# A change to a kernel

A Trainium2 kernel in Tile for eight cores. Each change is traced through the code before it is run; then its result is given, and at the end why.

## The inputs

From the reference program:

~~~python
kernel_name = 'mk_macaron_d2_jaxref_r8_ade980'
~~~

The reference program's inputs, by name, type and shape, before any split over the cores:

~~~text
L0_attn_x: bfloat16 [4, 512, 256]
L0_attn_Wq: bfloat16 [256, 256]
L0_attn_Wk: bfloat16 [256, 16]
L0_attn_Wv: bfloat16 [256, 16]
L0_attn_Wo: bfloat16 [256, 256]
L0_ffn_gate_w: bfloat16 [8, 256]
L0_ffn_gate_bias: bfloat16 [8]
L0_ffn_shared_gw: bfloat16 [704, 256]
L0_ffn_shared_dw: bfloat16 [256, 352]
L0_ffn_up_w: bfloat16 [8, 352, 256]
L0_ffn_down_w: bfloat16 [8, 256, 176]
L1_attn_in_proj_w: bfloat16 [1280, 256]
L1_attn_dt_in_proj_w: bfloat16 [128, 256]
L1_attn_dt_proj_w: bfloat16 [512, 128]
L1_attn_dt_proj_b: bfloat16 [512]
L1_attn_conv_w: bfloat16 [512, 4]
L1_attn_conv_b: bfloat16 [512]
L1_attn_A_log: bfloat16 [512, 16]
L1_attn_D: bfloat16 [512]
L1_attn_out_proj_w: bfloat16 [256, 512]
L1_ffn_gate_w: bfloat16 [64, 256]
L1_ffn_gu_w: bfloat16 [64, 128, 256]
L1_ffn_dp_w: bfloat16 [64, 256, 64]
L1_ffn_sh_gate_w: bfloat16 [64, 256]
L1_ffn_sh_up_w: bfloat16 [64, 256]
L1_ffn_sh_down_w: bfloat16 [256, 64]
L1_ffn_sh_gate1_w: bfloat16 [1, 256]
~~~

## The kernel

This version passes the check below. Parts that the changes do not touch are left out, as marked.

~~~python
import numpy as np
import ml_dtypes
import concourse.tile as tile
import concourse.bass as bass
from concourse import mybir
AF = mybir.ActivationFunctionType
OP = mybir.AluOpType
AX = mybir.AxisListType
F32 = mybir.dt.float32
BF = mybir.dt.bfloat16
FH = mybir.dt.float16
CORES = ("core_a", "core_b", "hbm")
GROUPS = [list(range(8))]
P = 128
NEG = -1e30
def input_shard_spec():
    return {
        "L0_attn_x": (("core_a", "core_b"), None, None),
        "L1_ffn_gu_w": (CORES, None, None),
        "L1_ffn_dp_w": (CORES, None, None),
    }
def _mask_tables():
    own = {0: (0, 3), 1: (1, 2)}
    qi = np.arange(P)[:, None]
    ki = np.arange(P)[None, :]
    def blk(qb, kb):
        if kb < qb:
            return np.zeros((P, P), np.float32)
        if kb > qb:
            return np.full((P, P), NEG, np.float32)
        return np.where(ki > qi, NEG, 0.0).astype(np.float32)
# ... lines 32 to 35 left out
        m1.append(np.concatenate(rows, axis=1))
        cols = [blk(lo, 0).T, blk(lo, 1).T, blk(hi, 3).T, blk(hi, 2).T]
        m2.append(np.concatenate(cols, axis=1))
    return (np.stack(m1).astype(ml_dtypes.bfloat16), np.stack(m2).astype(ml_dtypes.bfloat16))
def kernel(tc, ins, outs):
# ... lines 41 to 58 left out
    half = pid % 2
# ... lines 60 to 65 left out
    ):
        ncm = tc.sbuf_pool(name="nat", bufs=1)
        N = ncm.__enter__()
        cnt = [0]
        def evac(dst, src):
            cnt[0] += 1
            if cnt[0] % 2:
                v.tensor_copy(dst, src)
            else:
                s.copy(dst, src)
        def cload(shape, dtype, src, name, eng=None, pool=None):
            x = (pool or C).tile(shape, dtype, name=name)
            (eng or nc.sync).dma_start(out=x[:], in_=src)
            return x
        ident = cload([P, P], BF, id_d[:, :], "ident_sb")
        xb = C.tile([P, 2, 256], BF, name="xb")
# ... lines 82 to 84 left out
        identh = C.tile([P, P], FH, name="identh")
# ... lines 86 to 88 left out
        gbias = C.tile([P, 8], BF, name="gbias")
        nc.sync.dma_start(out=gbias[:], in_=ins["L0_ffn_gate_bias"][:].partition_broadcast(P))
        up0n = N.tile([P, 22, 256], BF, name="up0n")
# ... lines 92 to 96 left out
        sg0n = N.tile([P, 6, 256], BF, name="sg0n")
        sgw = ins["L0_ffn_shared_gw"]
        for yg in range(2):
            nc.sync.dma_start(
                out=sg0n[:, yg * 3 : yg * 3 + 2, :],
                in_=sgw[yg * 352 : yg * 352 + 256, :].rearrange("(t p) c -> p t c", p=P),
            )
            nc.sync.dma_start(out=sg0n[0:96, yg * 3 + 2, :], in_=sgw[yg * 352 + 256 : yg * 352 + 352, :])
        dn0n = N.tile([P, 2, 8, 176], BF, name="dn0n")
        for cc in range(2):
            nc.sync.dma_start(
                out=dn0n[:, cc, :, :],
                in_=ins["L0_ffn_down_w"][:, cc * 128 : (cc + 1) * 128, :].rearrange("e p h -> p e h"),
            )
        sd0n = cload([P, 2, 352], BF, ins["L0_ffn_shared_dw"].rearrange("(a p) h -> p a h", p=P), "sd0n", pool=N)
        gu1n = N.tile([P, 8, 256], BF, name="gu1n")
        for e in range(8):
            nc.scalar.dma_start(
                out=gu1n[e * 16 : (e + 1) * 16, :, :],
                in_=ins["L1_ffn_gu_w"][e].rearrange("(t i) c -> i t c", i=16),
            )
        dp1n = N.tile([P, 2, 8, 64], BF, name="dp1n")
        for cc in range(2):
            nc.scalar.dma_start(
                out=dp1n[:, cc, :, :],
                in_=ins["L1_ffn_dp_w"][:, cc * 128 : (cc + 1) * 128, :].rearrange("e p h -> p e h"),
            )
        sh1n = N.tile([P, 256], BF, name="sh1n")
        nc.scalar.dma_start(out=sh1n[0:64, :], in_=ins["L1_ffn_sh_gate_w"][:, :])
        nc.scalar.dma_start(out=sh1n[64:128, :], in_=ins["L1_ffn_sh_up_w"][:, :])
        shd1n = cload([P, 2, 64], BF, ins["L1_ffn_sh_down_w"].rearrange("(a p) h -> p a h", p=P), "shd1n", nc.scalar, pool=N)
        g1n = N.tile([P, 256], BF, name="g1n")
        nc.scalar.dma_start(out=g1n[0:64, :], in_=ins["L1_ffn_gate_w"][:, :])
        nc.scalar.dma_start(out=g1n[64:65, :], in_=ins["L1_ffn_sh_gate1_w"][:, :])
        wqn = cload([P, 2, 256], BF, ins["L0_attn_Wq"].rearrange("(a p) o -> p a o", p=P), "wqn")
        wkn = cload([P, 2, 16], BF, ins["L0_attn_Wk"].rearrange("(a p) o -> p a o", p=P), "wkn")
        wvn = cload([P, 2, 16], BF, ins["L0_attn_Wv"].rearrange("(a p) o -> p a o", p=P), "wvn")
        won = cload([P, 2, 256], BF, ins["L0_attn_Wo"].rearrange("(a p) o -> p a o", p=P), "won")
        mq = C.tile([P, 768], BF, name="mq")
        nc.sync.dma_start(out=mq[:], in_=m1_d[bass.ds(half, 1), :, :].rearrange("a p f -> p (a f)"))
        mk = C.tile([P, 4, 128], BF, name="mk")
        nc.sync.dma_start(out=mk[:], in_=m2_d[bass.ds(half, 1), :, :].rearrange("a p (b f) -> p (a b) f", b=4))
        losel = cload([P, 4], F32, nq_d[:, :], "losel_sb")
        kone = cload([P, 1], F32, kb_d[:, :], "kone_sb")
        inw = ins["L1_attn_in_proj_w"]
        zn = N.tile([P, 2, 256], BF, name="zn")
        cn = N.tile([P, 2, 256], BF, name="cn")
        xn_w = N.tile([P, 2, 256], BF, name="xn_w")
        bn = N.tile([64, 256], BF, name="bn")
        dtpn = N.tile([P, 2, 128], BF, name="dtpn")
        par = N.tile([P, 2, 24], BF, name="par")
        for m in range(2):
            for gg in range(4):
                ps = slice(gg * 32, gg * 32 + 32)
                off = half * 256 + (gg * 64 + m * 32)
                g.dma_start(out=zn[ps, m, :], in_=inw[bass.ds(off, 32), :])
                g.dma_start(out=cn[ps, m, :], in_=inw[bass.ds(off + 768, 32), :])
                for r in range(2):
                    g.dma_start(
                        out=xn_w[gg * 32 + r * 16 : gg * 32 + r * 16 + 16, m, :],
                        in_=inw[bass.ds(half * 64 + (512 + gg * 16), 16), :],
                    )
                g.dma_start(out=dtpn[ps, m, :], in_=ins["L1_attn_dt_proj_w"][bass.ds(off, 32), :])
                g.dma_start(out=par[ps, m, 0:4], in_=ins["L1_attn_conv_w"][bass.ds(off, 32), :])
                g.dma_start(out=par[ps, m, 4:5], in_=ins["L1_attn_conv_b"][bass.ds(off, 32)].unsqueeze(1))
                g.dma_start(out=par[ps, m, 5:6], in_=ins["L1_attn_dt_proj_b"][bass.ds(off, 32)].unsqueeze(1))
                g.dma_start(out=par[ps, m, 6:7], in_=ins["L1_attn_D"][bass.ds(off, 32)].unsqueeze(1))
                g.dma_start(out=par[ps, m, 8:24], in_=ins["L1_attn_A_log"][bass.ds(off, 32), :])
        g.dma_start(out=bn[:], in_=inw[bass.ds(half * 64 + 640, 64), :])
        dtin = cload([P, 256], BF, ins["L1_attn_dt_in_proj_w"][:, :], "dtin", nc.gpsimd, pool=N)
        opn = N.tile([P, 2, 2, 256], BF, name="opn")
        for w in range(2):
            off = half * 256 if w == 0 else 256 - half * 256
            g.dma_start(
                out=opn[:, w, :, :],
                in_=ins["L1_attn_out_proj_w"][:, bass.ds(off, 256)].rearrange("(a p) o -> p a o", p=P),
            )
        sb_np = np.zeros((64, 16, P), np.float32)
        sc_np = np.zeros((P, 16, P), np.float32)
        for n in range(16):
            for q in range(P):
                sb_np[q // 32 * 16 + n, n, q] = 1.0
                sc_np[q // 16 * 16 + n, n, q] = 1.0
        selB_d = nc.inline_tensor(sb_np.astype(ml_dtypes.bfloat16), name="selB")
        selC_d = nc.inline_tensor(sc_np.astype(ml_dtypes.bfloat16), name="selC")
        selB = cload([64, 16, P], BF, selB_d[:, :, :], "selB_sb", nc.gpsimd)
        selC = cload([P, 16, P], BF, selC_d[:, :, :], "selC_sb", nc.gpsimd)
        def transposes(items, dst, cols=P):
            n = len(items)
            i = 0
            while i < n:
                k = min(8, n - i)
                dt_ = items[i].dtype
                ps = TP.tile([P, 8, P], dt_, name="tpb")
                pr = items[i].free_size()
                for j in range(k):
                    t.transpose(ps[0:pr, j, 0:cols], items[i + j], (ident if dt_ == BF else identh)[0:cols, 0:cols])
                evac(dst[:, i : i + k, :], ps[0:pr, 0:k, 0:cols])
                i += k
        xr = [C.tile([P, 256], F32, name=f"xr{h}") for h in range(2)]
        for h in range(2):
            v.tensor_copy(xr[h][:], xb[:, h, :])
        mhalf = C.tile([P, 1], F32, name="mhalf")
        g.memset(mhalf[:], -0.5)
        def ln(h, fp32):
            st = W.tile([P, 6], F32, name="st")
            mv = W.tile([P, 2], F32, name="mv")
            rs = W.tile([P, 1], F32, name="rs")
            v.bn_stats(st[:], xr[h][:])
            v.bn_aggr(mv[:], st[:])
            v.tensor_scalar(rs[:], mv[:, 1:2], 1e-5, None, OP.add)
            g.tensor_tensor(rs[:], rs[:], mhalf[:], OP.pow)
            xn = W.tile([P, 256], F32 if fp32 else FH, name="xn32" if fp32 else "xnb")
            v.tensor_scalar(xn[:], xr[h][:], mv[:, 0:1], rs[:], OP.subtract, OP.mult)
            return xn
        def ln_t32(tag):
            xT = W.tile([P, 2, 256], FH, name="xT")
            xT32 = W.tile([P, 2, 256], F32, name="xT32")
            for h in range(2):
                xn = ln(h, True)
                ps = MM.tile([P, 2, 128], F32, name="mm")
                for k in range(2):
                    t.transpose(ps[:, k, :], xn[:, k * 128 : (k + 1) * 128], ident32[:])
                v.tensor_copy(xT[:, :, h * 128 : (h + 1) * 128], ps[:])
                s.copy(xT32[:, :, h * 128 : (h + 1) * 128], ps[:])
            return xT, xT32
        def ln_t(dst):
            for h in range(2):
                xn = ln(h, False)
                ps = TP.tile([P, 8, P], FH, name="tpb")
                for k in range(2):
                    t.transpose(ps[:, k, :], xn[:, k * 128 : (k + 1) * 128], identh[:])
                evac(dst[:, :, h * 128 : (h + 1) * 128], ps[:, 0:2, :])
        g0T = C.tile([P, 2, 8], F32, name="g0T")
        transposes([g0n[:, k * 128 : (k + 1) * 128] for k in range(2)], g0T[:], cols=8)
        g1T = C.tile([P, 2, 65], F32, name="g1T")
        up0T = C.tile([P, 44, P], BF, name="up0T")
        sg0T = C.tile([P, 12, P], BF, name="sg0T")
        dn0T = C.tile([P, 22, P], BF, name="dn0T")
        sd0T = C.tile([P, 6, P], BF, name="sd0T")
        order = []
        for T in range(11):
            order += [T, 11 + T]
        up_pos = {}
        items = []
        for i, tt in enumerate(order):
            up_pos[tt] = i
            items += [up0n[:, tt, k * 128 : (k + 1) * 128] for k in range(2)]
        transposes(items, up0T[:])
        transposes([sg0n[:, a, k * 128 : (k + 1) * 128] for a in (0, 1, 3, 4) for k in range(2)], sg0T[:, 0:8, :])
        transposes([sg0n[0:96, a, k * 128 : (k + 1) * 128] for a in (2, 5) for k in range(2)], sg0T[:, 8:12, 0:96], cols=96)
        dn0r = N.tile([P, 2, 11, 8, 16], BF, name="dn0r")
        for cc in range(2):
            g.tensor_copy(dn0r[:, cc, :, :, :], dn0n[:, cc, :, :].rearrange("p e (t i) -> p t e i", i=16))
        transposes(
            [dn0r[:, cc, T, :, :].rearrange("p e i -> p (e i)") for T in range(11) for cc in range(2)], dn0T[:]
        )
        transposes([sd0n[:, cc, T * 128 : (T + 1) * 128] for T in range(2) for cc in range(2)], sd0T[:, 0:4, :])
        transposes([sd0n[:, cc, 256:352] for cc in range(2)], sd0T[0:96, 4:6, :])
        mine1 = N.tile([P, 3072], BF, name="mine1")
        every1 = C.tile([P, 8, 3072], BF, name="every1")
        transposes(
            [gu1n[:, tt, k * 128 : (k + 1) * 128] for tt in range(8) for k in range(2)],
            mine1[:, 0:2048].rearrange("p (a b) -> p a b", b=P),
        )
        dp1r = N.tile([P, 2, 4, 8, 16], BF, name="dp1r")
        for cc in range(2):
            g.tensor_copy(dp1r[:, cc, :, :, :], dp1n[:, cc, :, :].rearrange("p e (t i) -> p t e i", i=16))
        transposes(
            [dp1r[:, cc, T, :, :].rearrange("p e i -> p (e i)") for T in range(4) for cc in range(2)],
            mine1[:, 2048:3072].rearrange("p (a b) -> p a b", b=P),
        )
        def allgather(mine, every):
            with tc.collective(replica_groups=GROUPS, shared_outs=[every[:]], sems=1) as cc:
                (recv,) = cc.sems
                cc.remote_dma_broadcast_einops(every[:], mine[:], remote_sem=recv, repeat="R p f -> S p R f")
                cc.wait_inc(recv, 16, acquire=[every[:]])
        allgather(mine1, every1)
        def ffn0():
            xT, xT32 = ln_t32("a")
            wb = W.tile([P, 256], FH, name="wb0")
            for h in range(2):
                lg = MM.tile([P, 8], F32, name="mm")
                for k in range(2):
                    t.matmul(lg[:], xT32[:, k, h * 128 : (h + 1) * 128], g0T[:, k, :], start=k == 0, stop=k == 1)
                sc = W.tile([P, 8], F32, name="sc")
                s.activation(sc[:], lg[:], AF.Tanh, scale=0.5)
                v.tensor_scalar(sc[:], sc[:], 0.5, 0.5, OP.mult, OP.add)
                sb = W.tile([P, 8], F32, name="sb")
                v.tensor_tensor(sb[:], sc[:], gbias[:], OP.add)
                m8 = W.tile([P, 8], F32, name="m8")
                v.max(m8[:], sb[:])
                wt = W.tile([P, 8], F32, name="wt")
                sm = W.tile([P, 1], F32, name="sm")
                v.scalar_tensor_tensor(wt[:], sb[:], m8[:, 1:2], sc[:], OP.is_ge, OP.mult, accum_out=sm[:])
                v.reciprocal(sm[:], sm[:])
                wr = W.tile([P, 8, 16], FH, name="wr")
                v.tensor_scalar(wr[:], wt[:].unsqueeze(2).broadcast_to([P, 8, 16]), sm[:], None, OP.mult)
                ps = TP.tile([P, 8, P], FH, name="tpb")
                t.transpose(ps[:, 0, :], wr[:].rearrange("p a b -> p (a b)"), identh[:])
                evac(wb[:, h * 128 : (h + 1) * 128], ps[:, 0, :])
            tiles = []
            for T in range(2):
                tiles.append((
                    lambda k, T=T: sg0T[:, (2 + T) * 2 + k, :],
                    lambda k, T=T: sg0T[:, T * 2 + k, :],
                    sd0T[:, T * 2 : T * 2 + 2, :].rearrange("p a b -> p (a b)"), None, P))
            for T in range(10):
                tiles.append((
                    lambda k, T=T: up0T[:, up_pos[T] * 2 + k, :],
                    lambda k, T=T: up0T[:, up_pos[11 + T] * 2 + k, :],
                    dn0T[:, T * 2 : T * 2 + 2, :].rearrange("p a b -> p (a b)"), wb, P))
            T = 10
            a = tiles + [(
                lambda k: up0T[:, up_pos[10] * 2 + k, :],
                lambda k: up0T[:, up_pos[21] * 2 + k, :],
                dn0T[:, 20:22, :].rearrange("p a b -> p (a b)"), wb, P)]
            last = (
                lambda k: sg0T[:, 10 + k, 0:96],
                lambda k: sg0T[:, 8 + k, 0:96],
                sd0T[0:96, 4:6, :].rearrange("p a b -> p (a b)"), None, 96)
            ffn_groups(xT, a, last)
        def ffn_groups(xT, tiles, last):
            full = list(tiles)
            if len(full) % 2:
                single = full.pop()
                groups = [full[i : i + 2] for i in range(0, len(full), 2)] + [[single], [last]]
            else:
                groups = [full[i : i + 2] for i in range(0, len(full), 2)] + [[last]]
            ffn_run(xT, groups)
        def ffn_run(xT, groups):
            acc = [ACC.tile([P, 256], F32, name="acc") for _ in range(2)]
            total = sum(len(x) for x in groups)
            done = [0]
            def down(pair, hb):
                for j, tl in enumerate(pair):
                    M = tl[4]
                    for h in range(2):
                        t.matmul(acc[h][:], hb[0:M, j, h * 128 : (h + 1) * 128], tl[2],
                                 start=done[0] == 0, stop=done[0] == total - 1)
                    done[0] += 1
            pend = []
            for pair in groups:
                n = len(pair)
                M = pair[0][4]
                pg = MM.tile([P, 2, 256], F32, name="mm")
                pu = MM.tile([P, 2, 256], F32, name="mm")
# ... lines 344 to 347 left out
                sg = W.tile([P, 2, 256], FH, name="sg", bufs=3)
                s.activation(sg[0:M, 0:n, :], pg[0:M, 0:n, :], AF.Silu)
                hb = W.tile([P, 2, 256], FH, name="hb", bufs=4)
                wb = pair[0][3]
                if wb is None:
                    v.tensor_tensor(hb[0:M, 0:n, :], sg[0:M, 0:n, :], pu[0:M, 0:n, :], OP.mult)
                else:
                    tb = W.tile([P, 2, 256], FH, name="tb", bufs=3)
                    v.tensor_tensor(tb[0:M, 0:n, :], sg[0:M, 0:n, :], pu[0:M, 0:n, :], OP.mult)
                    v.tensor_tensor(hb[0:M, 0:n, :], tb[0:M, 0:n, :],
                                    wb[0:M, :].unsqueeze(1).broadcast_to([M, n, 256]), OP.mult)
                pend.append((pair, hb))
                if len(pend) > 2:
# ... lines 361 to 363 left out
            for h in range(2):
                v.scalar_tensor_tensor(xr[h][:], acc[h][:], 0.5, xr[h][:], OP.mult, OP.add)
        def attention(A):
            xT, xT32 = ln_t32("c")
            xlo = W.tile([P, 2, 256], FH, name="xlo")
            v.tensor_tensor(xlo[:], xT32[:], xT[:], OP.subtract)
            def project(ps, lhs, sel, dst):
                n = len(lhs)
                for a in range(n):
                    for x_, st in ((xT, True), (xlo, False)):
                        for k in range(2):
                            t.matmul(ps[:, a, :], lhs[a][:, k, :], x_[:, k, :], start=st and k == 0, stop=(not st) and k == 1)
                hi = W.tile([P, 2, 256], FH, name="qhi")
                s.activation(hi[:, 0:n, :], ps[:, 0:n, :], AF.Identity, scale=losel[:, 2 * sel : 2 * sel + 1],
                             bias=kone[:] if sel else 0.0)
                v.scalar_tensor_tensor(dst, ps[:, 0:n, :], losel[:, 2 * sel + 1 : 2 * sel + 2], hi[:, 0:n, :], OP.mult, OP.add)
            mine = A.tile([P, 288], FH, name="kv_mine")
            ps = MM.tile([P, 2, 256], F32, name="mm")
            project(ps, [wkp], 1, mine[:, 0:256].unsqueeze(1))
            for h in range(2):
                pv = MM.tile([P, 512], F32, name="mm")
                for k in range(2):
                    t.matmul(pv[:, 0:16], xT[:, k, h * 128 : (h + 1) * 128], wvn[:, k, :], start=k == 0, stop=k == 1)
                s.copy(mine[:, 256 + h * 16 : 272 + h * 16], pv[:, 0:16])
            every = A.tile([P, 8, 288], FH, name="kv_every")
            allgather(mine, every)
            qT = A.tile([P, 8, 256], FH, name="qT")
            for i in range(0, 8, 2):
                pq = MM.tile([P, 2, 256], F32, name="mm")
                project(pq, [wqp[:, :, (i + a) * 128 : (i + a + 1) * 128] for a in range(2)], 0, qT[:, i : i + 2, :])
            kT = A.tile([P, 2, 256], FH, name="kT")
            vv = A.tile([P, 2, 2, 17], FH, name="vv")
            vpid = v.partition_id()
            base = vpid // 2 * 2
            v.memset(vv[:], 1.0)
            v.tensor_copy(kT[:], every[:, bass.ds(base, 2), 0:256])
            v.tensor_copy(
                vv[:, :, :, 0:16], every[:, bass.ds(base, 2), 256:288].rearrange("p a (b d) -> p a b d", d=16)
            )
            nmp = A.tile([P, 2, 8, 2, 64], FH, name="nmp")
            v.memset(nmp[:], 0.0)
            for h in (1, 0):
                nk = 512 if h else 256
                mx = W.tile([P, 16], F32, name="mx")
                moff = 256 if h else 0
                for i in range(8):
                    for j in range(2):
                        S = MM.tile([P, 512], F32, name="mm")
# ... lines 412 to 414 left out
                        junk = A.tile([P, 512], BF, name="junk", bufs=2)
# ... lines 416 to 419 left out
                qa = A.tile([P, 8, 128], FH, name=f"qa{h}")
                for ih in range(2):
                    pn = MM.tile([P, 4, 128], F32, name="mm")
# ... lines 423 to 427 left out
                pT = A.tile([P, len(kblocks), 4, 4, 128], FH, name=f"pT{h}")
                for kb, (sl, hf, mi) in enumerate(kblocks):
                    for j in range(4):
                        S = MM.tile([P, 512], F32, name="mm")
# ... lines 432 to 436 left out
                po = ACC.tile([P, 16, 17], F32, name="acc")
# ... lines 438 to 442 left out
                rc = W.tile([P, 16], F32, name="rc")
                v.reciprocal(rc[:], po[:, :, 16])
                at = W.tile([P, 16, 16], FH, name="at")
                v.tensor_tensor(at[:], po[:, :, 0:16], rc[:].unsqueeze(2).broadcast_to([P, 16, 16]), OP.mult)
                aps = TP.tile([P, 8, P], FH, name="tpb")
                for k in range(2):
                    t.transpose(aps[:, k, :], at[:, k * 8 : (k + 1) * 8, :].rearrange("p a b -> p (a b)"), identh[:])
                aT = W.tile([P, 2, 128], FH, name="aT")
                evac(aT[:], aps[:, 0:2, :])
                pw = ACC.tile([P, 256], F32, name="acc")
# ... lines 453 to 455 left out
        wqp = C.tile([P, 2, 1024], BF, name="wqp")
# ... lines 457 to 461 left out
        wkp = C.tile([P, 2, 128], BF, name="wkp")
# ... lines 463 to 467 left out
        sh1T = C.tile([P, 2, P], BF, name="sh1T")
        shd1T = C.tile([64, 2, P], BF, name="shd1T")
        def ffn1():
            xT, xT32 = ln_t32("b")
            wb = W.tile([P, 9, 256], FH, name="wb1", bufs=1)
            for h in range(2):
                lg = MM.tile([P, 65], F32, name="mm")
                for k in range(2):
                    t.matmul(lg[:], xT32[:, k, h * 128 : (h + 1) * 128], g1T[:, k, :], start=k == 0, stop=k == 1)
                l = W.tile([P, 65], F32, name="l")
                v.tensor_copy(l[:], lg[:])
                m8 = W.tile([P, 8], F32, name="m8")
                v.max(m8[:], l[:, 0:64])
                nm = W.tile([P, 1], F32, name="nm")
                v.tensor_scalar(nm[:], m8[:, 0:1], -0.5, None, OP.mult)
                rp = W.tile([P, 64], F32, name="rp")
                v.match_replace(rp[:], m8[:], l[:, 0:64], NEG)
                th = W.tile([P, 65], F32, name="th")
                s.activation(th[:, 0:64], l[:, 0:64], AF.Tanh, scale=0.5, bias=nm[:])
                s.activation(th[:, 64:65], l[:, 64:65], AF.Tanh, scale=0.5)
                den = W.tile([P, 64], F32, name="den")
                v.tensor_scalar(den[:], th[:, 0:64], -1.0, 1.0, OP.mult, OP.add)
                v.reciprocal(den[:], den[:])
                v.scalar_tensor_tensor(den[:], th[:, 0:64], 1.0, den[:], OP.add, OP.mult)
                msk = W.tile([P, 64], F32, name="msk")
                v.tensor_tensor(msk[:], rp[:], l[:, 0:64], OP.not_equal)
                wt = W.tile([P, 64], F32, name="wt1")
                sm = W.tile([P, 1], F32, name="sm")
                v.scalar_tensor_tensor(wt[:], den[:], 1.0, msk[:], OP.mult, OP.mult, accum_out=sm[:])
                v.reciprocal(sm[:], sm[:])
                wr = W.tile([P, 72, 16], FH, name="wr1")
                v.tensor_scalar(wr[:, 0:64, :], wt[:].unsqueeze(2).broadcast_to([P, 64, 16]), sm[:], None, OP.mult)
                v.tensor_scalar(th[:, 64:65], th[:, 64:65], 0.5, 0.5, OP.mult, OP.add)
                v.tensor_copy(wr[:, 64:72, :].rearrange("p a b -> p (a b)"), th[:, 64:65].broadcast_to([P, 128]))
                wrf = wr[:].rearrange("p a b -> p (a b)")
                for a in range(0, 9, 8):
                    n = min(8, 9 - a)
                    ps = TP.tile([P, 8, P], FH, name="tpb")
                    for j in range(n):
                        t.transpose(ps[:, j, :], wrf[:, (a + j) * 128 : (a + j + 1) * 128], identh[:])
                    evac(wb[:, a : a + n, h * 128 : (h + 1) * 128], ps[:, 0:n, :])
            tiles = []
            for r in range(8):
                for T in range(4):
                    tiles.append((
                        lambda k, r=r, T=T: every1[:, r, (T * 2 + k) * 128 : (T * 2 + k + 1) * 128],
                        lambda k, r=r, T=T: every1[:, r, ((4 + T) * 2 + k) * 128 : ((4 + T) * 2 + k + 1) * 128],
                        every1[:, r, 2048 + T * 256 : 2048 + (T + 1) * 256], wb[:, r, :], P))
            last = (lambda k: sh1T[:, k, 0:64], lambda k: sh1T[:, k, 64:128],
                    shd1T[:].rearrange("p a b -> p (a b)"), wb[:, 8, :], 64)
            ffn_groups(xT, tiles, last)
        zT = C.tile([P, 4, P], BF, name="zT")
        cT = C.tile([P, 4, P], BF, name="cT")
        bT = C.tile([P, 2, 64], BF, name="bT")
        xcT = C.tile([P, 16, P], FH, name="xcT")
        dtinT = C.tile([P, 2, P], BF, name="dtinT")
        dtpT = C.tile([P, 2, P], BF, name="dtpT")
        opT = C.tile([P, 8, P], BF, name="opT")
        par32 = C.tile([P, 2, 24], F32, name="par32")
        Aneg = C.tile([P, 2, 16], F32, name="Aneg")
        diagD = C.tile([P, 2, P], BF, name="diagD")
        def mamba_prep():
            g.tensor_copy(par32[:, :, 0:7], par[:, :, 0:7])
            g.tensor_copy(par32[:, :, 8:24], par[:, :, 8:24])
            s.activation(Aneg[:], par32[:, :, 8:24], AF.Exp)
            g.tensor_scalar(Aneg[:], Aneg[:], -1.0, None, OP.mult)
            for m in range(2):
                g.tensor_scalar(diagD[:, m, :], ident[:], par32[:, m, 6:7], None, OP.mult)
            xs = N.tile([P, 2, 4, 256], FH, name="xs")
            for m in range(2):
                for k in range(4):
                    g.tensor_scalar(xs[:, m, k, :], xn_w[:, m, :], par32[:, m, k : k + 1], None, OP.mult)
            h2 = [slice(0, 128), slice(128, 256)]
            transposes([zn[:, m, h2[k]] for m in range(2) for k in range(2)], zT[:])
            transposes([cn[:, m, h2[k]] for m in range(2) for k in range(2)], cT[:])
            transposes([bn[:, h2[k]] for k in range(2)], bT[:], cols=64)
            transposes([xs[:, m, a, h2[k]] for m in range(2) for a in range(4) for k in range(2)], xcT[:])
            transposes([dtin[:, h2[k]] for k in range(2)], dtinT[:])
            transposes([dtpn[:, m, :] for m in range(2)], dtpT[:])
            opr = N.tile([P, 2, 2, 2, 4, 32], BF, name="opr")
            for w in range(2):
                for cc in range(2):
                    g.tensor_copy(opr[:, w, cc, :, :, :], opn[:, w, cc, :].rearrange("p (g m q) -> p m g q", g=4, m=2))
            transposes(
                [opr[:, w, cc, m, :, :].rearrange("p g q -> p (g q)")
                 for w in range(2) for m in range(2) for cc in range(2)], opT[:])
        def mamba(A):
            mine = A.tile([P, 2, 256], FH, name="xt_mine")
            ln_t(mine)
            mf = A.tile([P, 512], FH, name="xt_mine_f")
            v.tensor_copy(mf[:], mine[:].rearrange("p a b -> p (a b)"))
            every = A.tile([P, 8, 512], FH, name="xt_every")
            allgather(mf, every)
            vpid = v.partition_id()
            base = vpid // 2 * 2
            xT = A.tile([P, 2, 515], FH, name="m_xT")
            v.memset(xT[:, :, 0:3], 0.0)
            for sl in range(2):
                src = every[:, bass.ds(base + sl, 1), :].rearrange("p a (k t) -> p (a k) t", k=2)
                for hf in range(2):
                    blk = (sl, 3 - sl)[hf]
                    v.tensor_copy(xT[:, :, 3 + blk * 128 : 3 + (blk + 1) * 128], src[:, :, hf * 128 : (hf + 1) * 128])
            def proj(lhs, M, ps, pairs=None):
                for k in range(2):
                    t.matmul(ps[0:M, :], lhs(k), xT[:, k, 3:515], start=k == 0, stop=k == 1)
            xa = A.tile([P, 2, 512], FH, name="xa")
            zs = A.tile([P, 2, 512], FH, name="zs")
            for m in range(2):
                ps = MM.tile([P, 512], F32, name="mm")
# ... lines 577 to 581 left out
            for m in range(2):
                ps = MM.tile([P, 512], F32, name="mm")
                proj(lambda k: zT[:, m * 2 + k, :], P, ps)
                s.activation(zs[:, m, :], ps[:], AF.Silu)
            ps = MM.tile([P, 512], F32, name="mm")
            proj(lambda k: dtinT[:, k, :], P, ps)
            di = A.tile([P, 512], FH, name="m_di")
            v.tensor_copy(di[:], ps[:])
            dtS = A.tile([P, 2, 512], F32, name="m_dt")
            dtx = A.tile([P, 2, 512], BF, name="m_dtx")
            for m in range(2):
                ps = MM.tile([P, 512], F32, name="mm")
                t.matmul(ps[:], dtpT[:, m, :], di[:], start=True, stop=True)
                s.activation(dtS[:, m, :], ps[:], AF.Softplus, bias=par32[:, m, 5:6])
                v.tensor_tensor(dtx[:, m, :], dtS[:, m, :], xa[:, m, :], OP.mult)
            BT = A.tile([64, 512], FH, name="m_BT")
            ps = MM.tile([P, 512], F32, name="mm")
            proj(lambda k: bT[:, k, :], 64, ps)
            v.tensor_copy(BT[:], ps[0:64, :])
            CT = A.tile([P, 2, 512], FH, name="m_CT")
            for m in range(2):
                ps = MM.tile([P, 512], F32, name="mm")
                proj(lambda k: cT[:, m * 2 + k, :], P, ps)
                v.tensor_copy(CT[:, m, :], ps[:])
            ya = [ACC.tile([P, 512], F32, name="acc") for _ in range(2)]
            for m in range(2):
                t.matmul(ya[m][:], diagD[:, m, :], xa[:, m, :], start=True, stop=False)
            for n in range(16):
                pb = MM.tile([P, 512], F32, name="mm")
                t.matmul(pb[:], selB[:, n, :], BT[:], start=True, stop=True)
                Bb = A.tile([P, 512], FH, name="Bb", bufs=2)
                s.copy(Bb[:], pb[:])
                u = A.tile([P, 2, 512], BF, name="u", bufs=2)
                v.tensor_tensor(u[:], dtx[:], Bb[:].unsqueeze(1).broadcast_to([P, 2, 512]), OP.mult)
                for m in range(2):
                    dA = A.tile([P, 512], F32, name="dA", bufs=4)
                    s.activation(dA[:], dtS[:, m, :], AF.Exp, scale=Aneg[:, m, n : n + 1])
                    hh = A.tile([P, 512], BF, name="hh", bufs=3)
                    v.tensor_tensor_scan(hh[:], dA[:], u[:, m, :], 0.0, OP.mult, OP.add)
                    pc = MM.tile([P, 512], F32, name="mm")
                    t.matmul(pc[:], selC[:, n, :], CT[:, m, :], start=True, stop=True)
                    Cb = A.tile([P, 512], FH, name="Cb", bufs=4)
                    s.copy(Cb[:], pc[:])
                    hc = A.tile([P, 512], BF, name="hc", bufs=4)
                    g.tensor_tensor(hc[:], hh[:], Cb[:], OP.mult)
                    t.matmul(ya[m][:], ident[:], hc[:], start=False, stop=n == 15)
            y2 = A.tile([P, 2, 512], BF, name="m_y2")
            for m in range(2):
                v.tensor_tensor(y2[:, m, :], ya[m][:], zs[:, m, :], OP.mult)
            vh = vpid % 2
            ym = A.tile([P, 2, 256], BF, name="y_mine")
            yo = A.tile([P, 2, 256], BF, name="y_own")
            v.tensor_copy(ym[:, :, 0:128], y2[:, :, bass.ds(128 - vh * 128, 128)])
            v.tensor_copy(ym[:, :, 128:256], y2[:, :, bass.ds(vh * 128 + 256, 128)])
            v.tensor_copy(yo[:, :, 0:128], y2[:, :, bass.ds(vh * 128, 128)])
            v.tensor_copy(yo[:, :, 128:256], y2[:, :, bass.ds(384 - vh * 128, 128)])
            ymf = A.tile([P, 512], BF, name="y_mine_f")
            v.tensor_copy(ymf[:], ym[:].rearrange("p a b -> p (a b)"))
            yev = A.tile([P, 8, 512], BF, name="y_every")
            allgather(ymf, yev)
            yp = A.tile([P, 512], BF, name="y_part")
            v.tensor_copy(yp[:], yev[:, bass.ds(base + (1 - vh), 1), :].rearrange("p a f -> p (a f)"))
            for h in range(2):
                po = ACC.tile([P, 256], F32, name="acc")
                for w in range(2):
                    for m in range(2):
                        src = (yo[:, m, h * 128 : (h + 1) * 128], yp[:, m * 256 + h * 128 : m * 256 + (h + 1) * 128])[w]
                        t.matmul(po[:], src, opT[:, (w * 2 + m) * 2 : (w * 2 + m) * 2 + 2, :].rearrange("p a b -> p (a b)"),
                                 start=w == 0 and m == 0, stop=w == 1 and m == 1)
                v.tensor_tensor(xr[h][:], po[:], xr[h][:], OP.add)
        ffn0()
        transposes([g1n[0:65, k * 128 : (k + 1) * 128] for k in range(2)], g1T[:], cols=65)
        transposes([sh1n[:, k * 128 : (k + 1) * 128] for k in range(2)], sh1T[:])
        transposes([shd1n[:, cc, :] for cc in range(2)], shd1T[:])
        mamba_prep()
        ncm.__exit__(None, None, None)
        with tc.sbuf_pool(name="attn", bufs=1, reuse_waits="tile") as A:
            attention(A)
        ffn0()
        ffn1()
        with tc.sbuf_pool(name="mamba", bufs=1, reuse_waits="tile") as A:
            mamba(A)
        ffn1()
        ob = C.tile([P, 512], BF, name="ob")
        for h in range(2):
            v.tensor_copy(ob[:, h * 256 : (h + 1) * 256], xr[h][:])
        ocm = tc.sbuf_pool(name="outp", bufs=1, reuse_waits="tile")
        oe = ocm.__enter__().tile([P, 8, 512], BF, name="oe")
        allgather(ob, oe)
        ov = out.rearrange("b (k p) c -> p b k c", p=P)
        oev = oe[:].rearrange("p (b h) (f c) -> p b h f c", h=2, f=2)
# ... lines 673 to 678 left out
~~~

## The check

Each version is built for the chip and then run in the instruction-level simulator with its race detector on. The run must end, and the outputs must be finite and agree with the reference within bounds. A version can fail by a data race, a semaphore race, a deadlock, NaN or inf, wrong values, a read of memory that it has not written, or a refusal by the build. The simulator fills memory that was never written with NaN and refuses most reads of bytes that still belong to an earlier tile. Tile gives a tile its slot at its first write; tiles of one tag take their slots in the order in which the code first writes them, while other ready work may be reordered; a deadlock over slots is found when the kernel is built.

## Change 1, to the kernel above

~~~diff
--- before.py
+++ after.py
@@ -109,25 +109,27 @@
                 in_=ins["L0_ffn_down_w"][:, cc * 128 : (cc + 1) * 128, :].rearrange("e p h -> p e h"),
             )
         sd0n = cload([P, 2, 352], BF, ins["L0_ffn_shared_dw"].rearrange("(a p) h -> p a h", p=P), "sd0n", pool=N)
+        def load_ffn1():
+            for e in range(8):
+                nc.sync.dma_start(
+                    out=gu1n[e * 16 : (e + 1) * 16, :, :],
+                    in_=ins["L1_ffn_gu_w"][e].rearrange("(t i) c -> i t c", i=16),
+                )
+            for cc in range(2):
+                nc.sync.dma_start(
+                    out=dp1n[:, cc, :, :],
+                    in_=ins["L1_ffn_dp_w"][:, cc * 128 : (cc + 1) * 128, :].rearrange("e p h -> p e h"),
+                )
+            nc.sync.dma_start(out=sh1n[0:64, :], in_=ins["L1_ffn_sh_gate_w"][:, :])
+            nc.sync.dma_start(out=sh1n[64:128, :], in_=ins["L1_ffn_sh_up_w"][:, :])
+            nc.sync.dma_start(out=shd1n[:], in_=ins["L1_ffn_sh_down_w"].rearrange("(a p) h -> p a h", p=P))
+            nc.sync.dma_start(out=g1n[0:64, :], in_=ins["L1_ffn_gate_w"][:, :])
+            nc.sync.dma_start(out=g1n[64:65, :], in_=ins["L1_ffn_sh_gate1_w"][:, :])
         gu1n = N.tile([P, 8, 256], BF, name="gu1n")
-        for e in range(8):
-            nc.scalar.dma_start(
-                out=gu1n[e * 16 : (e + 1) * 16, :, :],
-                in_=ins["L1_ffn_gu_w"][e].rearrange("(t i) c -> i t c", i=16),
-            )
         dp1n = N.tile([P, 2, 8, 64], BF, name="dp1n")
-        for cc in range(2):
-            nc.scalar.dma_start(
-                out=dp1n[:, cc, :, :],
-                in_=ins["L1_ffn_dp_w"][:, cc * 128 : (cc + 1) * 128, :].rearrange("e p h -> p e h"),
-            )
         sh1n = N.tile([P, 256], BF, name="sh1n")
-        nc.scalar.dma_start(out=sh1n[0:64, :], in_=ins["L1_ffn_sh_gate_w"][:, :])
-        nc.scalar.dma_start(out=sh1n[64:128, :], in_=ins["L1_ffn_sh_up_w"][:, :])
-        shd1n = cload([P, 2, 64], BF, ins["L1_ffn_sh_down_w"].rearrange("(a p) h -> p a h", p=P), "shd1n", nc.scalar, pool=N)
+        shd1n = N.tile([P, 2, 64], BF, name="shd1n")
         g1n = N.tile([P, 256], BF, name="g1n")
-        nc.scalar.dma_start(out=g1n[0:64, :], in_=ins["L1_ffn_gate_w"][:, :])
-        nc.scalar.dma_start(out=g1n[64:65, :], in_=ins["L1_ffn_sh_gate1_w"][:, :])
         wqn = cload([P, 2, 256], BF, ins["L0_attn_Wq"].rearrange("(a p) o -> p a o", p=P), "wqn")
         wkn = cload([P, 2, 16], BF, ins["L0_attn_Wk"].rearrange("(a p) o -> p a o", p=P), "wkn")
         wvn = cload([P, 2, 16], BF, ins["L0_attn_Wv"].rearrange("(a p) o -> p a o", p=P), "wvn")
@@ -138,49 +140,36 @@
         nc.sync.dma_start(out=mk[:], in_=m2_d[bass.ds(half, 1), :, :].rearrange("a p (b f) -> p (a b) f", b=4))
         losel = cload([P, 4], F32, nq_d[:, :], "losel_sb")
         kone = cload([P, 1], F32, kb_d[:, :], "kone_sb")
+        load_ffn1()
         inw = ins["L1_attn_in_proj_w"]
         zn = N.tile([P, 2, 256], BF, name="zn")
         cn = N.tile([P, 2, 256], BF, name="cn")
-        xn_w = N.tile([P, 2, 256], BF, name="xn_w")
-        bn = N.tile([64, 256], BF, name="bn")
         dtpn = N.tile([P, 2, 128], BF, name="dtpn")
         par = N.tile([P, 2, 24], BF, name="par")
+        xbn = N.tile([P, 2, 256], BF, name="xbn")
+        nc.sync.dma_start(out=xbn[:], in_=inw[512:768, :].rearrange("(a p) c -> p a c", p=P))
+        def reps(src, m):
+            return src.rearrange("(g r p) c -> r g p c", g=8, p=16)[bass.ds(half * 2 + m, 1)].rearrange("r g p c -> (r g) p c")
         for m in range(2):
-            for gg in range(4):
-                ps = slice(gg * 32, gg * 32 + 32)
-                off = half * 256 + (gg * 64 + m * 32)
-                g.dma_start(out=zn[ps, m, :], in_=inw[bass.ds(off, 32), :])
-                g.dma_start(out=cn[ps, m, :], in_=inw[bass.ds(off + 768, 32), :])
-                for r in range(2):
-                    g.dma_start(
-                        out=xn_w[gg * 32 + r * 16 : gg * 32 + r * 16 + 16, m, :],
-                        in_=inw[bass.ds(half * 64 + (512 + gg * 16), 16), :],
-                    )
-                g.dma_start(out=dtpn[ps, m, :], in_=ins["L1_attn_dt_proj_w"][bass.ds(off, 32), :])
-                g.dma_start(out=par[ps, m, 0:4], in_=ins["L1_attn_conv_w"][bass.ds(off, 32), :])
-                g.dma_start(out=par[ps, m, 4:5], in_=ins["L1_attn_conv_b"][bass.ds(off, 32)].unsqueeze(1))
-                g.dma_start(out=par[ps, m, 5:6], in_=ins["L1_attn_dt_proj_b"][bass.ds(off, 32)].unsqueeze(1))
-                g.dma_start(out=par[ps, m, 6:7], in_=ins["L1_attn_D"][bass.ds(off, 32)].unsqueeze(1))
-                g.dma_start(out=par[ps, m, 8:24], in_=ins["L1_attn_A_log"][bass.ds(off, 32), :])
-        g.dma_start(out=bn[:], in_=inw[bass.ds(half * 64 + 640, 64), :])
-        dtin = cload([P, 256], BF, ins["L1_attn_dt_in_proj_w"][:, :], "dtin", nc.gpsimd, pool=N)
-        opn = N.tile([P, 2, 2, 256], BF, name="opn")
-        for w in range(2):
-            off = half * 256 if w == 0 else 256 - half * 256
-            g.dma_start(
-                out=opn[:, w, :, :],
-                in_=ins["L1_attn_out_proj_w"][:, bass.ds(off, 256)].rearrange("(a p) o -> p a o", p=P),
-            )
-        sb_np = np.zeros((64, 16, P), np.float32)
+            for dst, src in (
+                (zn[:, m, :], inw[0:512, :]),
+                (cn[:, m, :], inw[768:1280, :]),
+                (dtpn[:, m, :], ins["L1_attn_dt_proj_w"][:, :]),
+                (par[:, m, 0:4], ins["L1_attn_conv_w"][:, :]),
+                (par[:, m, 4:5], ins["L1_attn_conv_b"][:].unsqueeze(1)),
+                (par[:, m, 5:6], ins["L1_attn_dt_proj_b"][:].unsqueeze(1)),
+                (par[:, m, 6:7], ins["L1_attn_D"][:].unsqueeze(1)),
+                (par[:, m, 8:24], ins["L1_attn_A_log"][:, :]),
+            ):
+                nc.sync.dma_start(out=dst, in_=reps(src, m))
+        dtin = cload([P, 256], BF, ins["L1_attn_dt_in_proj_w"][:, :], "dtin", pool=N)
+        opn = cload([P, 2, 512], BF, ins["L1_attn_out_proj_w"].rearrange("(a p) o -> p a o", p=P), "opn", pool=N)
         sc_np = np.zeros((P, 16, P), np.float32)
         for n in range(16):
             for q in range(P):
-                sb_np[q // 32 * 16 + n, n, q] = 1.0
                 sc_np[q // 16 * 16 + n, n, q] = 1.0
-        selB_d = nc.inline_tensor(sb_np.astype(ml_dtypes.bfloat16), name="selB")
         selC_d = nc.inline_tensor(sc_np.astype(ml_dtypes.bfloat16), name="selC")
-        selB = cload([64, 16, P], BF, selB_d[:, :, :], "selB_sb", nc.gpsimd)
-        selC = cload([P, 16, P], BF, selC_d[:, :, :], "selC_sb", nc.gpsimd)
+        selC = cload([P, 16, P], BF, selC_d[:, :, :], "selC_sb")
         def transposes(items, dst, cols=P):
             n = len(items)
             i = 0
@@ -247,31 +236,33 @@
         transposes([sg0n[0:96, a, k * 128 : (k + 1) * 128] for a in (2, 5) for k in range(2)], sg0T[:, 8:12, 0:96], cols=96)
         dn0r = N.tile([P, 2, 11, 8, 16], BF, name="dn0r")
         for cc in range(2):
-            g.tensor_copy(dn0r[:, cc, :, :, :], dn0n[:, cc, :, :].rearrange("p e (t i) -> p t e i", i=16))
+            src = dn0n[:, cc, :, :].rearrange("p e (t i) -> p t e i", i=16)
+            v.tensor_copy(dn0r[:, cc, 0:6, :, :], src[:, 0:6, :, :])
+            s.copy(dn0r[:, cc, 6:11, :, :], src[:, 6:11, :, :])
         transposes(
             [dn0r[:, cc, T, :, :].rearrange("p e i -> p (e i)") for T in range(11) for cc in range(2)], dn0T[:]
         )
         transposes([sd0n[:, cc, T * 128 : (T + 1) * 128] for T in range(2) for cc in range(2)], sd0T[:, 0:4, :])
         transposes([sd0n[:, cc, 256:352] for cc in range(2)], sd0T[0:96, 4:6, :])
-        mine1 = N.tile([P, 3072], BF, name="mine1")
-        every1 = C.tile([P, 8, 3072], BF, name="every1")
-        transposes(
-            [gu1n[:, tt, k * 128 : (k + 1) * 128] for tt in range(8) for k in range(2)],
-            mine1[:, 0:2048].rearrange("p (a b) -> p a b", b=P),
-        )
-        dp1r = N.tile([P, 2, 4, 8, 16], BF, name="dp1r")
-        for cc in range(2):
-            g.tensor_copy(dp1r[:, cc, :, :, :], dp1n[:, cc, :, :].rearrange("p e (t i) -> p t e i", i=16))
-        transposes(
-            [dp1r[:, cc, T, :, :].rearrange("p e i -> p (e i)") for T in range(4) for cc in range(2)],
-            mine1[:, 2048:3072].rearrange("p (a b) -> p a b", b=P),
-        )
         def allgather(mine, every):
             with tc.collective(replica_groups=GROUPS, shared_outs=[every[:]], sems=1) as cc:
                 (recv,) = cc.sems
                 cc.remote_dma_broadcast_einops(every[:], mine[:], remote_sem=recv, repeat="R p f -> S p R f")
                 cc.wait_inc(recv, 16, acquire=[every[:]])
-        allgather(mine1, every1)
+        mine1 = C.tile([P, 3072], BF, name="mine1")
+        every1 = C.tile([P, 8, 3072], BF, name="every1")
+        def ffn1_shard():
+            transposes(
+                [gu1n[:, tt, k * 128 : (k + 1) * 128] for tt in range(8) for k in range(2)],
+                mine1[:, 0:2048].rearrange("p (a b) -> p a b", b=P),
+            )
+            dp1r = N.tile([P, 2, 4, 8, 16], BF, name="dp1r")
+            for cc in range(2):
+                v.tensor_copy(dp1r[:, cc, :, :, :], dp1n[:, cc, :, :].rearrange("p e (t i) -> p t e i", i=16))
+            transposes(
+                [dp1r[:, cc, T, :, :].rearrange("p e i -> p (e i)") for T in range(4) for cc in range(2)],
+                mine1[:, 2048:3072].rearrange("p (a b) -> p a b", b=P),
+            )
         def ffn0():
             xT, xT32 = ln_t32("a")
             wb = W.tile([P, 256], FH, name="wb0")
@@ -363,7 +354,7 @@
                 down(*p_)
             for h in range(2):
                 v.scalar_tensor_tensor(xr[h][:], acc[h][:], 0.5, xr[h][:], OP.mult, OP.add)
-        def attention(A):
+        def attention(A, first_ag=None):
             xT, xT32 = ln_t32("c")
             xlo = W.tile([P, 2, 256], FH, name="xlo")
             v.tensor_tensor(xlo[:], xT32[:], xT[:], OP.subtract)
@@ -387,6 +378,8 @@
                 s.copy(mine[:, 256 + h * 16 : 272 + h * 16], pv[:, 0:16])
             every = A.tile([P, 8, 288], FH, name="kv_every")
             allgather(mine, every)
+            if first_ag is not None:
+                first_ag()
             qT = A.tile([P, 8, 256], FH, name="qT")
             for i in range(0, 8, 2):
                 pq = MM.tile([P, 2, 256], F32, name="mm")
@@ -518,7 +511,7 @@
             ffn_groups(xT, tiles, last)
         zT = C.tile([P, 4, P], BF, name="zT")
         cT = C.tile([P, 4, P], BF, name="cT")
-        bT = C.tile([P, 2, 64], BF, name="bT")
+        bT = C.tile([P, 2, P], BF, name="bT")
         xcT = C.tile([P, 16, P], FH, name="xcT")
         dtinT = C.tile([P, 2, P], BF, name="dtinT")
         dtpT = C.tile([P, 2, P], BF, name="dtpT")
@@ -536,21 +529,19 @@
             xs = N.tile([P, 2, 4, 256], FH, name="xs")
             for m in range(2):
                 for k in range(4):
-                    g.tensor_scalar(xs[:, m, k, :], xn_w[:, m, :], par32[:, m, k : k + 1], None, OP.mult)
+                    g.tensor_scalar(xs[:, m, k, :], xbn[:, 0, :], par32[:, m, k : k + 1], None, OP.mult)
             h2 = [slice(0, 128), slice(128, 256)]
             transposes([zn[:, m, h2[k]] for m in range(2) for k in range(2)], zT[:])
             transposes([cn[:, m, h2[k]] for m in range(2) for k in range(2)], cT[:])
-            transposes([bn[:, h2[k]] for k in range(2)], bT[:], cols=64)
+            transposes([xbn[:, 1, h2[k]] for k in range(2)], bT[:])
             transposes([xs[:, m, a, h2[k]] for m in range(2) for a in range(4) for k in range(2)], xcT[:])
             transposes([dtin[:, h2[k]] for k in range(2)], dtinT[:])
             transposes([dtpn[:, m, :] for m in range(2)], dtpT[:])
-            opr = N.tile([P, 2, 2, 2, 4, 32], BF, name="opr")
-            for w in range(2):
-                for cc in range(2):
-                    g.tensor_copy(opr[:, w, cc, :, :, :], opn[:, w, cc, :].rearrange("p (g m q) -> p m g q", g=4, m=2))
-            transposes(
-                [opr[:, w, cc, m, :, :].rearrange("p g q -> p (g q)")
-                 for w in range(2) for m in range(2) for cc in range(2)], opT[:])
+            opr = N.tile([P, 2, 4, P], BF, name="opr")
+            for cc in range(2):
+                g.tensor_copy(opr[:, cc, :, :].rearrange("p r (g q) -> p r g q", q=16),
+                              opn[:, cc, :].rearrange("p (g r q) -> p r g q", r=4, q=16))
+            transposes([opr[:, cc, r, :] for r in range(4) for cc in range(2)], opT[:])
         def mamba(A):
             mine = A.tile([P, 2, 256], FH, name="xt_mine")
             ln_t(mine)
@@ -594,10 +585,10 @@
                 t.matmul(ps[:], dtpT[:, m, :], di[:], start=True, stop=True)
                 s.activation(dtS[:, m, :], ps[:], AF.Softplus, bias=par32[:, m, 5:6])
                 v.tensor_tensor(dtx[:, m, :], dtS[:, m, :], xa[:, m, :], OP.mult)
-            BT = A.tile([64, 512], FH, name="m_BT")
+            BT = A.tile([P, 512], FH, name="m_BT")
             ps = MM.tile([P, 512], F32, name="mm")
-            proj(lambda k: bT[:, k, :], 64, ps)
-            v.tensor_copy(BT[:], ps[0:64, :])
+            proj(lambda k: bT[:, k, :], P, ps)
+            v.tensor_copy(BT[:], ps[:])
             CT = A.tile([P, 2, 512], FH, name="m_CT")
             for m in range(2):
                 ps = MM.tile([P, 512], F32, name="mm")
@@ -608,13 +599,13 @@
                 t.matmul(ya[m][:], diagD[:, m, :], xa[:, m, :], start=True, stop=False)
             for n in range(16):
                 pb = MM.tile([P, 512], F32, name="mm")
-                t.matmul(pb[:], selB[:, n, :], BT[:], start=True, stop=True)
+                t.matmul(pb[:], selC[:, n, :], BT[:], start=True, stop=True)
                 Bb = A.tile([P, 512], FH, name="Bb", bufs=2)
                 s.copy(Bb[:], pb[:])
                 u = A.tile([P, 2, 512], BF, name="u", bufs=2)
                 v.tensor_tensor(u[:], dtx[:], Bb[:].unsqueeze(1).broadcast_to([P, 2, 512]), OP.mult)
                 for m in range(2):
-                    dA = A.tile([P, 512], F32, name="dA", bufs=4)
+                    dA = A.tile([P, 512], F32, name="dA", bufs=3)
                     s.activation(dA[:], dtS[:, m, :], AF.Exp, scale=Aneg[:, m, n : n + 1])
                     hh = A.tile([P, 512], BF, name="hh", bufs=3)
                     v.tensor_tensor_scan(hh[:], dA[:], u[:, m, :], 0.0, OP.mult, OP.add)
@@ -630,33 +621,32 @@
                 v.tensor_tensor(y2[:, m, :], ya[m][:], zs[:, m, :], OP.mult)
             vh = vpid % 2
             ym = A.tile([P, 2, 256], BF, name="y_mine")
-            yo = A.tile([P, 2, 256], BF, name="y_own")
+            yall = A.tile([P, 4, 256], BF, name="y_all")
             v.tensor_copy(ym[:, :, 0:128], y2[:, :, bass.ds(128 - vh * 128, 128)])
             v.tensor_copy(ym[:, :, 128:256], y2[:, :, bass.ds(vh * 128 + 256, 128)])
-            v.tensor_copy(yo[:, :, 0:128], y2[:, :, bass.ds(vh * 128, 128)])
-            v.tensor_copy(yo[:, :, 128:256], y2[:, :, bass.ds(384 - vh * 128, 128)])
+            v.tensor_copy(yall[:, bass.ds(vh * 2, 2), 0:128], y2[:, :, bass.ds(vh * 128, 128)])
+            v.tensor_copy(yall[:, bass.ds(vh * 2, 2), 128:256], y2[:, :, bass.ds(384 - vh * 128, 128)])
             ymf = A.tile([P, 512], BF, name="y_mine_f")
             v.tensor_copy(ymf[:], ym[:].rearrange("p a b -> p (a b)"))
             yev = A.tile([P, 8, 512], BF, name="y_every")
             allgather(ymf, yev)
-            yp = A.tile([P, 512], BF, name="y_part")
-            v.tensor_copy(yp[:], yev[:, bass.ds(base + (1 - vh), 1), :].rearrange("p a f -> p (a f)"))
+            v.tensor_copy(yall[:, bass.ds(2 - vh * 2, 2), :],
+                          yev[:, bass.ds(base + (1 - vh), 1), :].rearrange("p a (m f) -> p (a m) f", m=2))
             for h in range(2):
                 po = ACC.tile([P, 256], F32, name="acc")
-                for w in range(2):
-                    for m in range(2):
-                        src = (yo[:, m, h * 128 : (h + 1) * 128], yp[:, m * 256 + h * 128 : m * 256 + (h + 1) * 128])[w]
-                        t.matmul(po[:], src, opT[:, (w * 2 + m) * 2 : (w * 2 + m) * 2 + 2, :].rearrange("p a b -> p (a b)"),
-                                 start=w == 0 and m == 0, stop=w == 1 and m == 1)
+                for r in range(4):
+                    t.matmul(po[:], yall[:, r, h * 128 : (h + 1) * 128], opT[:, r * 2 : r * 2 + 2, :].rearrange("p a b -> p (a b)"),
+                             start=r == 0, stop=r == 3)
                 v.tensor_tensor(xr[h][:], po[:], xr[h][:], OP.add)
         ffn0()
+        ffn1_shard()
         transposes([g1n[0:65, k * 128 : (k + 1) * 128] for k in range(2)], g1T[:], cols=65)
         transposes([sh1n[:, k * 128 : (k + 1) * 128] for k in range(2)], sh1T[:])
         transposes([shd1n[:, cc, :] for cc in range(2)], shd1T[:])
         mamba_prep()
         ncm.__exit__(None, None, None)
         with tc.sbuf_pool(name="attn", bufs=1, reuse_waits="tile") as A:
-            attention(A)
+            attention(A, lambda: allgather(mine1, every1))
         ffn0()
         ffn1()
         with tc.sbuf_pool(name="mamba", bufs=1, reuse_waits="tile") as A:
~~~

### Trace

1. Hunks in order.
 - `load_ffn1()` moves the gu1n, dp1n, sh1n, shd1n and g1n loads from the scalar queue to sync, later in the code. `shd1n` becomes a plain N tile.
 - `xn_w` and `bn` become `xbn` [P,2,256]. `reps` replaces the 32-row loads of zn, cn, dtpn and par. `opn` becomes [P,2,512]. `selB` goes.
 - The `dn0r` copies split over Vector and Scalar. `mine1` moves from N to C, its filling goes into `ffn1_shard`, and its allgather becomes a callback in `attention`.
 - `bT` becomes [P,2,128], `opr` [P,2,4,128], `BT` [P,512]. `selC` serves B and C. `dA` has 3 bufs instead of 4.
 - `yo` and `yp` merge into `yall` [P,4,256], written at register-held offsets. The output matmuls run r = 0..3.

2. Are the moved names bound and written in time? `gu1n`, `dp1n`, `sh1n`, `shd1n` and `g1n` are assigned before the call `load_ffn1()`. Their first readers are in `ffn1_shard()` and the three `transposes` after the first `ffn0()`. Rows: gu1n is filled by 8 x 16 = 128, sh1n by 64 + 64, g1n in 0..64 and read as `g1n[0:65, ...]`. Every byte read has its DMA before it, and Tile derives the waits.

3. Which rows does `reps` take? `"(g r p) c -> r g p c"` with g=8, p=16 over 512 rows gives r=4 and row = g*64 + r*16 + p. Index r = half*2+m is 0, 1 on half 0 and 2, 3 on half 1, so the last start is 3 with count 1, in bounds. Partition g*16+p of slot m holds channel g*64+r*16+p. The ranges `inw[0:512]` and `inw[768:1280]` are the same ones the old offsets reached (largest old C row 768+480+31=1279).

4. Does the DMA accept a [8,16,c] source against a [128,c] destination? Element counts agree: 8*16*c. After the size-1 r is folded, strides are 64c, c, 1, all inside the DRAM tensor; only the DRAM side has the split, so the SBUF side takes partitions from dim 0 alone, as the Trainium skill's SBUF page requires. Merging a size-1 dim also occurs in `"a p f -> p (a f)"` for mq. The skill's DMA page picks the number of engines as a divisor of both slowest dims, here 8 and 128, so differing splits are representable. Whether the builder also insists on equal shapes is not shown; this stays a residual doubt.

5. x under the new order. Old code put x row gg*16 + q%16 under channel gg*64 + m*32 + q, so all four 16-channel blocks of a group share 16 x rows. The new channel g*64+r*16+p thus needs x row g*16+p, which is `xbn[:, 0, :]` at partition g*16+p, for any r. Conv taps come from `par32[:, m, k]`, loaded by the same `reps`. The order of `xs` items (m, a, k) and `xcT` are unchanged, so the conv lines left out see the same shape.

6. B and C. `xbn[:, 1, :]` holds rows 640..767, B of all 8 groups, at partition g*16+n. `selC` sets row q//16*16+n for column q; q=g*16+p picks g*16+n, the group's state n. First case q=0, n=0 picks 0; last q=127, n=15 picks 127. For C, partition g*16+n of `CT[:, m, :]` is row g*64+r*16+n, the C of channel block (g,r), as before. `bT` is [P,2,128] with default cols 128, `BT` takes `ps[:]` of 128 partitions, and selC contracts over 128: shapes agree, each matmul output is one 512-fp32 bank.

7. Do z, dt, D and A stay aligned? zn, dtpn and par all go through `reps` with the same m, so `zT`, `dtpT`, `diagD` and `Aneg` index the same channel per partition. par column 7 is never written, and the copies read 0:7 and 8:24 only. `dtin` is loaded whole.

8. Out projection. `opr[:, cc, r, g*16+q]` takes opn column g*64+r*16+q, matching y's partition order. The transposes list r outer, cc inner, giving `opT` slots r*2+cc; slots 0..7 fill its eight. The matmul for r reads r*2 and r*2+1, 256 columns. Start at r=0, stop at r=3: one group per `po`.

9. `yall` coverage. On vh=0 the own slots are 0..1 and the peer slots start at 2; on vh=1 own start at 2 and peer at 0. Two copies fill columns 0:128 and 128:256 of the own slots, one fills all 256 of the peer's. The peer's `ymf` is laid out (m f) with f=256, and `"p a (m f) -> p (a m) f"` gives [P,2,256], equal to the destination. Its r is (1-vh)*2+m, the slot written. So all 1024 elements are written before the four reads. Can the PE read early behind register-held writes? Writes and reads name one tile, `yall`, and Tile tracks accesses; for any sound range each matmul waits for the Vector writes.

10. The moved allgather. `mine1` is filled by `ffn1_shard()`, columns 0:2048 from 16 transposed blocks and 2048:3072 from 8, in full, before `attention`. It now lives in C, so closing N frees nothing the send reads. Each allgather owns its `recv` semaphore (`sems=1`) with `wait_inc(recv, 16, acquire=[every[:]])`. All cores issue the kv gather then this one, in the same order. `every1` is first read in `ffn1`, afterwards; no earlier reader conflicts.

11. New engine operands. The `dn0r` copies cover T 0:6 on Vector and 6:11 on Scalar, disjoint and complete, SBUF to SBUF. `dp1r` on Vector is likewise legal. GpSimd's new operands (`xbn`, `opn`, `opr`) are SBUF, as the PSUM page demands.

12. Slots and space. `dA` at 3 bufs: each `dA` is written by the Exp and read only by the scan; the fourth, n=1 m=1, waits for the first's scan, which needs nothing later. No cycle. C: mine1 +6144, selB -4096, bT +256, net +2304 bytes. The mamba pool: dA -2048, yall +2048, yo and yp -2048, BT unchanged per partition at 1024; net -2048. C plus mamba grows 256 bytes. C plus N falls; attn grows 2304, but its pool is smaller than mamba's. W's bufs are in lines left out, so no total can be formed; a refusal for space is possible but not shown.

13. Weighing: index maps, coverage and waits all close. The riskiest new access is the register-offset write into `yall`, closed by complementary starts `vh * 2` and `2 - vh * 2`. The residue is builder refusal, by DMA shape or by 256 bytes. The forecast is that the version passes.

Verdict before the run: it passes the check (chance of passing: 80 in 100).

### Result

The version passed the check.

## Why change 1 passed

A near version deadlocked:

~~~text
concourse.bass_interp.DeadlockException: Deadlock detected!
Tile mm_786 (needed by I-787, InstMatmult from kernel.py::366) is waiting for a slot of tag 'mm' (without tag= or offset=, a tile's tag is its name) of pool 'mm' (bufs=4); all of that tag's slots are held by mm_747, mm_755, mm_759, mm_774.
If the tiles on a line above must be live at the same time, raise bufs= for their tag or give some of them another tag.
Core 0, ins I-710, BassTilePoolBoundary (release boundary of pool nat) from kernel.py::647 deadlocked waiting for instruction I-771, InstRemoteDMABroadcastHostgenTriggerAnt from kernel.py::250 to complete in instruction I-710
[cut]
~~~

From that version to this one:

~~~diff
--- before.py
+++ after.py
@@ -250,5 +250,5 @@
                 cc.remote_dma_broadcast_einops(every[:], mine[:], remote_sem=recv, repeat="R p f -> S p R f")
                 cc.wait_inc(recv, 16, acquire=[every[:]])
-        mine1 = N.tile([P, 3072], BF, name="mine1")
+        mine1 = C.tile([P, 3072], BF, name="mine1")
         every1 = C.tile([P, 8, 3072], BF, name="every1")
         def ffn1_shard():
@@ -606,5 +606,5 @@
                 v.tensor_tensor(u[:], dtx[:], Bb[:].unsqueeze(1).broadcast_to([P, 2, 512]), OP.mult)
                 for m in range(2):
-                    dA = A.tile([P, 512], F32, name="dA", bufs=4)
+                    dA = A.tile([P, 512], F32, name="dA", bufs=3)
                     s.activation(dA[:], dtS[:, m, :], AF.Exp, scale=Aneg[:, m, n : n + 1])
                     hh = A.tile([P, 512], BF, name="hh", bufs=3)
~~~

The easiest place to break was the lifetime of `mine1`. `ffn1_shard()` fills it before `ncm.__exit__(None, None, None)`, but the broadcast that reads it is sent by `first_ag()` inside `attention`, after that exit and after `allgather(mine, every)`. The line that keeps this right is `mine1 = C.tile([P, 3072], BF, name="mine1")`.

The near version has `N.tile` there. Its message says I-710, the release boundary of pool nat, waits for I-771, a remote broadcast trigger, to complete. The message does not name the buffer, but `mine1` is the only nat tile that the printed code broadcasts, so I-771 is that send. The way back is cut off and therefore likely: attention's tiles in pool attn wait for the boundary, the `mm` tiles whose results go into them stay held (mm_747, mm_755, mm_759, mm_774 hold all four slots), and I-771 comes after the kv work in code order.

The rule, from the message and code: a pool's release waits for every reader of its tiles, so a reader that has to wait for work that needs the release closes a cycle. In `C` no nat release depends on the send.

The `dA` edit, `bufs=4` to `bufs=3`, likely pays for space: -2048 bytes against `mine1`'s 6144 now held during mamba. A run with only one of the two edits: not run.

The trace in hindsight. Step 10 decided it: "closing N frees nothing the send reads" names the line that the near version lacks. It did not follow what an N tile would do to the nat release and the `mm` slots, and step 13 ranked `yall` as the riskiest access instead.

Step 12's sums recount correctly: 6144 - 4096 + 256 = 2304 for C, and -2048 for mamba. Its claim that attn is smaller than mamba rests partly on `kblocks`, which is left out. Step 4's doubt about the split DMA source and step 12's doubt about space are settled by the pass, for the build and simulator; no chip run is shown.

To carry over. When a collective's send is moved past the close of a pool, check which pool owns its source tile: if the closing pool owns it, the release waits for the send, and the send must not have to wait for work that needs that release.
